# Sharing two PSUM accumulators between the first and second CIN contractions, with a reordered step schedule

A Trainium2 kernel in raw Bass, reviewed for correctness before it was run.

## The reference

~~~python
import numpy as np
import jax
import jax.numpy as jnp
def _softmax(x, axis=-1):
    return jax.nn.softmax(x, axis=axis)
def _gelu(x):
    return jax.nn.gelu(x, approximate=True)
def _silu(x):
    return jax.nn.silu(x)
def _sigmoid(x):
    return jax.nn.sigmoid(x)
def _layernorm(x, axis=-1, eps=1e-05):
    m = jnp.mean(x, axis=axis, keepdims=True)
    v = jnp.var(x, axis=axis, keepdims=True)
    return (x - m) / jnp.sqrt(v + eps)
def _scatter_add(tgt, idx, src, axis=0):
    return tgt.at[idx].add(src)
def _segment_sum(src, seg, n):
    return jax.ops.segment_sum(src, seg, n)
kernel_name = 'mk_rec_standalone_d1_rec_r8_aa93ec'
def setup_inputs(seed: int=0):
    np.random.seed(seed)
    _w = jnp.asarray
    def _rec_inputs():
        import jax
        import jax.numpy as jnp
        _rk = jax.random.key(seed)
        r_dense = -0.000171701 + 0.999137 * jax.random.normal(jax.random.fold_in(_rk, 1), (2048, 13), jnp.float32)
        r_sparse = jnp.stack([jax.random.randint(jax.random.fold_in(jax.random.fold_in(_rk, 2), 0), (2048,), 0, 9998, jnp.int32), jax.random.randint(jax.random.fold_in(jax.random.fold_in(_rk, 2), 1), (2048,), 2, 1250, jnp.int32), jax.random.randint(jax.random.fold_in(jax.random.fold_in(_rk, 2), 2), (2048,), 9, 9998, jnp.int32), jax.random.randint(jax.random.fold_in(jax.random.fold_in(_rk, 2), 3), (2048,), 2, 9995, jnp.int32), jax.random.randint(jax.random.fold_in(jax.random.fold_in(_rk, 2), 4), (2048,), 1, 9995, jnp.int32), jax.random.randint(jax.random.fold_in(jax.random.fold_in(_rk, 2), 5), (2048,), 1, 1250, jnp.int32), jax.random.randint(jax.random.fold_in(jax.random.fold_in(_rk, 2), 6), (2048,), 0, 9999, jnp.int32), jax.random.randint(jax.random.fold_in(jax.random.fold_in(_rk, 2), 7), (2048,), 0, 1250, jnp.int32), jax.random.randint(jax.random.fold_in(jax.random.fold_in(_rk, 2), 8), (2048,), 5, 9997, jnp.int32), jax.random.randint(jax.random.fold_in(jax.random.fold_in(_rk, 2), 9), (2048,), 1, 9999, jnp.int32), jax.random.randint(jax.random.fold_in(jax.random.fold_in(_rk, 2), 10), (2048,), 1, 9995, jnp.int32), jax.random.randint(jax.random.fold_in(jax.random.fold_in(_rk, 2), 11), (2048,), 2, 9997, jnp.int32), jax.random.randint(jax.random.fold_in(jax.random.fold_in(_rk, 2), 12), (2048,), 1, 9999, jnp.int32), jax.random.randint(jax.random.fold_in(jax.random.fold_in(_rk, 2), 13), (2048,), 2, 9995, jnp.int32), jax.random.randint(jax.random.fold_in(jax.random.fold_in(_rk, 2), 14), (2048,), 6, 1250, jnp.int32), jax.random.randint(jax.random.fold_in(jax.random.fold_in(_rk, 2), 15), (2048,), 0, 1250, jnp.int32), jax.random.randint(jax.random.fold_in(jax.random.fold_in(_rk, 2), 16), (2048,), 1, 9997, jnp.int32), jax.random.randint(jax.random.fold_in(jax.random.fold_in(_rk, 2), 17), (2048,), 2, 9996, jnp.int32), jax.random.randint(jax.random.fold_in(jax.random.fold_in(_rk, 2), 18), (2048,), 4, 1250, jnp.int32), jax.random.randint(jax.random.fold_in(jax.random.fold_in(_rk, 2), 19), (2048,), 3, 9993, jnp.int32), jax.random.randint(jax.random.fold_in(jax.random.fold_in(_rk, 2), 20), (2048,), 2, 9993, jnp.int32), jax.random.randint(jax.random.fold_in(jax.random.fold_in(_rk, 2), 21), (2048,), 2, 1250, jnp.int32), jax.random.randint(jax.random.fold_in(jax.random.fold_in(_rk, 2), 22), (2048,), 6, 1250, jnp.int32), jax.random.randint(jax.random.fold_in(jax.random.fold_in(_rk, 2), 23), (2048,), 0, 9999, jnp.int32), jax.random.randint(jax.random.fold_in(jax.random.fold_in(_rk, 2), 24), (2048,), 4, 9999, jnp.int32), jax.random.randint(jax.random.fold_in(jax.random.fold_in(_rk, 2), 25), (2048,), 0, 9999, jnp.int32)], axis=1)
        return (r_dense, r_sparse)
    r_dense, r_sparse = _rec_inputs()
    def _L0_rec_setup():
        import jax, jax.numpy as jnp
        import numpy as np
        B, M, V, E, ND = (512, 26, 1250, 32, 13)
        CIN_LAYERS = (128, 128)
        DEEP = (1024, 512, 256)
        DEEP_IN = M * E + ND
        CIN_CORES = sum((h - h // 2 for h in CIN_LAYERS))
        def _xdeepfm(sparse, dense, tables, lin_sparse_w, lin_dense_w, conv1_w, conv1_b, conv2_w, conv2_b, cin_w, cin_b, W1, b1, W2, b2, W3, b3, deep_w, deep_b, bias):
            feat_idx = jnp.arange(M)
            emb = tables[feat_idx, sparse]
            linear_out = lin_sparse_w[feat_idx, sparse].sum(-1) + dense @ lin_dense_w
            x0 = emb
            xk = emb
            res = []
            for w, bb in ((conv1_w, conv1_b), (conv2_w, conv2_b)):
                h = xk.shape[1]
                hp = jnp.einsum('bhd,bmd->bhmd', xk, x0).reshape(-1, h * M, E)
                xn = jax.nn.sigmoid(jnp.einsum('oi,bid->bod', w, hp) + bb[None, :, None])
                half = xn.shape[1] // 2
                xk = xn[:, :half]
                res.append(xn[:, half:])
            cin_feat = jnp.concatenate(res, axis=1).sum(-1)
            cin_out = (cin_feat @ cin_w + cin_b)[:, 0]
            deep_x = jnp.concatenate([emb.reshape(-1, M * E), dense], axis=-1)
            h1 = jnp.tanh(deep_x @ W1 + b1)
            h2 = jnp.tanh(h1 @ W2 + b2)
            h3 = jnp.tanh(h2 @ W3 + b3)
            deep_out = (h3 @ deep_w + deep_b)[:, 0]
            return linear_out + cin_out + deep_out + bias[0]
        key = jax.random.key(seed)
        ks = jax.random.split(key, 20)
        def n(k, shp, s=0.05):
            return jax.random.normal(k, shp, dtype=jnp.float32) * s
        inp = {}
        inp['sparse'] = jax.random.randint(ks[0], (B, M), 0, V)
        inp['dense'] = jax.random.normal(ks[1], (B, ND), dtype=jnp.float32)
        inp['tables'] = n(ks[2], (M, V, E))
        inp['lin_sparse_w'] = n(ks[3], (M, V))
        inp['lin_dense_w'] = n(ks[4], (ND,))
        inp['conv1_w'] = n(ks[5], (CIN_LAYERS[0], M * M))
        inp['conv1_b'] = jnp.zeros((CIN_LAYERS[0],), jnp.float32)
        inp['conv2_w'] = n(ks[6], (CIN_LAYERS[1], CIN_LAYERS[0] // 2 * M))
        inp['conv2_b'] = jnp.zeros((CIN_LAYERS[1],), jnp.float32)
        inp['cin_w'] = n(ks[7], (CIN_CORES, 1))
        inp['cin_b'] = jnp.zeros((1,), jnp.float32)
        dims = [DEEP_IN] + list(DEEP)
        inp['W1'] = n(ks[8], (dims[0], dims[1]))
        inp['b1'] = jnp.zeros((dims[1],), jnp.float32)
        inp['W2'] = n(ks[9], (dims[1], dims[2]))
        inp['b2'] = jnp.zeros((dims[2],), jnp.float32)
        inp['W3'] = n(ks[10], (dims[2], dims[3]))
        inp['b3'] = jnp.zeros((dims[3],), jnp.float32)
        inp['deep_w'] = n(ks[11], (dims[3], 1))
        inp['deep_b'] = jnp.zeros((1,), jnp.float32)
        inp['bias'] = jnp.zeros((1,), jnp.float32)
        return inp
    _L0_rec_all = _L0_rec_setup()
    _L0_rec_in = {k: v for k, v in _L0_rec_all.items() if k in ('tables', 'lin_sparse_w', 'lin_dense_w', 'conv1_w', 'conv1_b', 'conv2_w', 'conv2_b', 'cin_w', 'cin_b', 'W1', 'b1', 'W2', 'b2', 'W3', 'b3', 'deep_w', 'deep_b', 'bias')}
    del _L0_rec_all
    return {'r_dense': r_dense, 'r_sparse': r_sparse, 'L0_rec_tables': _L0_rec_in['tables'], 'L0_rec_lin_sparse_w': _L0_rec_in['lin_sparse_w'], 'L0_rec_lin_dense_w': _L0_rec_in['lin_dense_w'], 'L0_rec_conv1_w': _L0_rec_in['conv1_w'], 'L0_rec_conv1_b': _L0_rec_in['conv1_b'], 'L0_rec_conv2_w': _L0_rec_in['conv2_w'], 'L0_rec_conv2_b': _L0_rec_in['conv2_b'], 'L0_rec_cin_w': _L0_rec_in['cin_w'], 'L0_rec_cin_b': _L0_rec_in['cin_b'], 'L0_rec_W1': _L0_rec_in['W1'], 'L0_rec_b1': _L0_rec_in['b1'], 'L0_rec_W2': _L0_rec_in['W2'], 'L0_rec_b2': _L0_rec_in['b2'], 'L0_rec_W3': _L0_rec_in['W3'], 'L0_rec_b3': _L0_rec_in['b3'], 'L0_rec_deep_w': _L0_rec_in['deep_w'], 'L0_rec_deep_b': _L0_rec_in['deep_b'], 'L0_rec_bias': _L0_rec_in['bias']}
def reference(r_dense, r_sparse, L0_rec_tables, L0_rec_lin_sparse_w, L0_rec_lin_dense_w, L0_rec_conv1_w, L0_rec_conv1_b, L0_rec_conv2_w, L0_rec_conv2_b, L0_rec_cin_w, L0_rec_cin_b, L0_rec_W1, L0_rec_b1, L0_rec_W2, L0_rec_b2, L0_rec_W3, L0_rec_b3, L0_rec_deep_w, L0_rec_deep_b, L0_rec_bias):
    import jax
    import jax.numpy as jnp
    def _L0_rec_ref(sparse, dense, tables, lin_sparse_w, lin_dense_w, conv1_w, conv1_b, conv2_w, conv2_b, cin_w, cin_b, W1, b1, W2, b2, W3, b3, deep_w, deep_b, bias):
        import jax, jax.numpy as jnp
        import numpy as np
        B, M, V, E, ND = (512, 26, 1250, 32, 13)
        CIN_LAYERS = (128, 128)
        DEEP = (1024, 512, 256)
        DEEP_IN = M * E + ND
        CIN_CORES = sum((h - h // 2 for h in CIN_LAYERS))
        def _xdeepfm(sparse, dense, tables, lin_sparse_w, lin_dense_w, conv1_w, conv1_b, conv2_w, conv2_b, cin_w, cin_b, W1, b1, W2, b2, W3, b3, deep_w, deep_b, bias):
            feat_idx = jnp.arange(M)
            emb = tables[feat_idx, sparse]
            linear_out = lin_sparse_w[feat_idx, sparse].sum(-1) + dense @ lin_dense_w
            x0 = emb
            xk = emb
            res = []
            for w, bb in ((conv1_w, conv1_b), (conv2_w, conv2_b)):
                h = xk.shape[1]
                hp = jnp.einsum('bhd,bmd->bhmd', xk, x0).reshape(-1, h * M, E)
                xn = jax.nn.sigmoid(jnp.einsum('oi,bid->bod', w, hp) + bb[None, :, None])
                half = xn.shape[1] // 2
                xk = xn[:, :half]
                res.append(xn[:, half:])
            cin_feat = jnp.concatenate(res, axis=1).sum(-1)
            cin_out = (cin_feat @ cin_w + cin_b)[:, 0]
            deep_x = jnp.concatenate([emb.reshape(-1, M * E), dense], axis=-1)
            h1 = jnp.tanh(deep_x @ W1 + b1)
            h2 = jnp.tanh(h1 @ W2 + b2)
            h3 = jnp.tanh(h2 @ W3 + b3)
            deep_out = (h3 @ deep_w + deep_b)[:, 0]
            return linear_out + cin_out + deep_out + bias[0]
        return _xdeepfm(sparse, dense, tables, lin_sparse_w, lin_dense_w, conv1_w, conv1_b, conv2_w, conv2_b, cin_w, cin_b, W1, b1, W2, b2, W3, b3, deep_w, deep_b, bias)
    y = _L0_rec_ref(r_sparse, r_dense, L0_rec_tables, L0_rec_lin_sparse_w, L0_rec_lin_dense_w, L0_rec_conv1_w, L0_rec_conv1_b, L0_rec_conv2_w, L0_rec_conv2_b, L0_rec_cin_w, L0_rec_cin_b, L0_rec_W1, L0_rec_b1, L0_rec_W2, L0_rec_b2, L0_rec_W3, L0_rec_b3, L0_rec_deep_w, L0_rec_deep_b, L0_rec_bias)
    return y
_drawn_inputs = setup_inputs
def setup_inputs(seed=0):
    import zlib
    import numpy as np
    out = dict(_drawn_inputs(seed))
    spreads = {'L0_rec_conv1_b': (0.0, 0.408),
     'L0_rec_conv2_b': (0.0, 0.344),
     'L0_rec_b1': (0.0, 0.8),
     'L0_rec_b2': (0.0, 0.8),
     'L0_rec_b3': (0.0, 0.8)}
    factors = {'r_dense': 3.433,
     'L0_rec_tables': 8.0,
     'L0_rec_lin_sparse_w': 4.042,
     'L0_rec_lin_dense_w': 4.359,
     'L0_rec_conv1_w': 8.0,
     'L0_rec_conv2_w': 8.0,
     'L0_rec_W1': 2.692,
     'L0_rec_W3': 3.826,
     'L0_rec_deep_w': 2.855}
    for name, (base, spread) in spreads.items():
        noise = np.random.default_rng([zlib.crc32(name.encode()), seed]).standard_normal(out[name].shape)
        drawn = base * np.exp(spread * noise) if base else spread * noise
        out[name] = jnp.asarray(drawn.astype(out[name].dtype))
    for name, factor in factors.items():
        out[name] = (out[name] * factor).astype(out[name].dtype)
    return out
~~~

## The kernel before

This version passed the check below.

Parts that the change does not touch are left out, as marked.

~~~python
from contextlib import ExitStack
import numpy as np
import concourse.bass as bass
from concourse import mybir
F32 = mybir.dt.float32
F32R = mybir.dt.float32r
I32 = mybir.dt.int32
ALU = mybir.AluOpType
ACT = mybir.ActivationFunctionType
AX_X = mybir.AxisListType.X
P = 128
B, M, V, D, ND = 2048, 26, 1250, 32, 13
ROW = D + 1
TILES = B // P
STEP_D = 8
STEPS = D // STEP_D
Q = STEP_D // 2
COLS = STEP_D * P
CHUNK = 512
H = 64
PAIRS = M // 2
K1 = 3
NU = PAIRS + K1
F1N, F2N, F3N = 1024, 512, 256
KD = 7
DEEP_ROWS = M * ROW + ND
LAST_E = M * ROW - (KD - 1) * P
LAST_K = LAST_E + ND
X_LOADS = 2 * (KD + 1)
X_LOADED_AT = range(F1N // P, F1N // P + 4)
GROUPS = B // CHUNK
QUARTER = P // 4
PAIR_ROWS = ((1, slice(QUARTER, 3 * QUARTER)), (0, slice(0, QUARTER)), (0, slice(3 * QUARTER, P)))
def second_of_pair(p):
    return int(QUARTER <= p < 3 * QUARTER)
ACCS = [(0, m) for m in range(F1N // P)] + [(1, m) for m in range(F2N // P)] + [(2, m) for m in range(F3N // P)]
LAYER_ROWS = (KD, F1N // P, F2N // P)
HIDDEN = (F1N + F2N) // P
assert len(ACCS) % 2 == 0
PER_GROUP = 16
ORDER = [0, 1, 2, 3, 8, 4, 5, 6, 9, 7, 10, 11, 12]
BY_PE = (3, 4, 9, 10)
assert sorted(ORDER) == list(range(PAIRS))
COPIED = ((0,), (1, 2), (5, 6), (7, 8), (11, 12))
BY_DMA = tuple(n for ns in COPIED for n in ns)
assert sorted(BY_PE + BY_DMA) == list(range(PAIRS))
STEP_WORK = (
    ("fill", (("K", 0), ("K", 1), ("K", 2))),
    ("of_last", (8, 9, 10)),
    ("fill", (("D", 0), ("D", 1))),
    ("of_last", (11, 12)),
    ("first", 0),
    ("fill", (3, 4)),
    ("of_this", (0, 1, 2)),
    ("first", 1),
    ("fill", (9, 10)),
    ("of_this", (3, 4, 5, 6, 7)),
)
LEFT = tuple(n for kind, what in STEP_WORK if kind == "of_last" for n in what)
DEEP_PARTS = range(0, 3), range(3, KD - 1), range(KD - 1, KD)
TURNS = (0,), (1, 2)
SLOTS = 3
PRO_FILLS = 6
DUMPS = 2
HALF_DUMPS = 3
DEEP_STEP = 1
def step_fills(sl, ahead):
    fills = [use for kind, what in STEP_WORK if kind == "fill" for use in what]
    if ahead == 0 and sl == STEPS - 1:
        fills = [use for use in fills if not is_k(use)]
    if ahead == 0 or sl != DEEP_STEP:
        fills = [use for use in fills if not is_d(use)]
    return fills
def is_k(use):
    return isinstance(use, tuple) and use[0] == "K"
def is_d(use):
    return isinstance(use, tuple) and use[0] == "D"
def is_product(use):
    return isinstance(use, int)
def group_of(n):
    return int(2 * ORDER[n] >= PER_GROUP)
assert all(group_of(n) != group_of(n + 1) for n in BY_PE if n + 1 in BY_PE)
def fill_at(sl, use, ahead):
    return sum(len(step_fills(i, ahead)) for i in range(sl)) + step_fills(sl, ahead).index(use)
def before(place, ahead):
    past = [(-1, use) for use in step_fills(STEPS - 1, 1)]
    here = [(sl, use) for sl in range(STEPS) for use in step_fills(sl, ahead)]
    return (past + here)[len(past) + place - SLOTS]
TILE_FILLS = sum(len(step_fills(sl, 1)) for sl in range(STEPS))
assert TILE_FILLS % SLOTS == 0 and PRO_FILLS % SLOTS == 0
AHEAD = 5, 12, 19
assert AHEAD[-1] <= M
ROW_LOADS = 4
FIRST_FIELDS = range(0, 12), range(12, 24), range(24, M)
# ... lines 95 to 103 left out
def build(nc, table, sparse, dense_t, lin_dense, pair_a, pair_b, diag_ab, w2rows, conv1_b, conv2_b,
          cin_w, scalars, W1, b1, W2, b2, W3, b3, deep_w, select, ident_f, out):
    with ExitStack() as ctx:
        def sb(name, shape, dt=F32):
            return ctx.enter_context(nc.sbuf_tensor(name, shape, dt))
        def pb(name, shape, dt=F32):
            return ctx.enter_context(nc.psum_tensor(name, shape, dt))
        def sem(name):
            return ctx.enter_context(nc.semaphore(name))
# ... lines 113 to 134 left out
        IDX_N = TILES * M
# ... lines 136 to 140 left out
        w1a = at_start(K1 * P, 3 * IDX_N, "p (k o) -> p k o", k=K1)
        w1b = at_start(K1 * P, 3 * IDX_N + K1 * P, "p (k o) -> p k o", k=K1)
        cin = ExitStack()
        def sc(name, shape, dt=F32):
            return cin.enter_context(nc.sbuf_tensor(name, shape, dt))
        idx_all = sc("idx_all", [P, TILES, M], I32)
        idx_stage = sc("idx_stage", [P, M], I32)
        emb = sc("emb", [P, M, ROW])
        deep_t = sc("deep_t", [P, KD, P])
        deep_halves = sc("deep_halves", [P, 2, KD, P], F32R)
        sel = sc("sel", [P, NU, P], F32R)
        w1s = sc("w1s", [P, K1, P])
        w2s = sc("w2s", [P, PAIRS, H])
        sq = [sc(f"sq{k}", [P, COLS]) for k in range(K1)]
        hp = [sc(f"hp{i}", [P, COLS]) for i in range(len(BY_PE))]
        xb_all = sc("xb", [P, len(BY_DMA) * COLS])
# ... lines 157 to 160 left out
        dense_lo = [xb[7 + i][0:ND, :].bitcast(F32R) for i in range(2)]
        x0t = [sc(f"x0t{i}", [P, CHUNK], F32R) for i in range(STEPS)]
        xk = [sc(f"xk{i}", [P, COLS]) for i in range(2)]
        r1 = sc("r1", [P, STEPS + 1, CHUNK])
        r2 = sc("r2", [P, STEPS + 1, CHUNK])
        cin.close()
        w_hi.append(sb("w_hi1", [P, F1N // P, P], F32R))
        w_lo.append(sb("w_lo1", [P, F1N // P, P], F32R))
        h_raw = [sb(f"h_raw{i}", [P, CHUNK]) for i in range(2)]
        h_hi = sb("h_hi", [P, HIDDEN, CHUNK], F32R)
        h_lo = sb("h_lo", [P, HIDDEN, CHUNK], F32R)
        h3 = sb("h3", [P, F3N // P, B])
        bc = [pb(f"bc{i}", [P, COLS]) for i in range(SLOTS)]
        xn = pb("xn", [P, CHUNK])
        y2 = pb("y2", [P, CHUNK])
        x0_rows = nc.dram_tensor("x0_rows", (TILES, M * ROW, P), F32, kind="Internal").ap()
        dense_halves = nc.dram_tensor("dense_halves", (2, ND, B), F32, kind="Internal").ap()
        x0_halves = nc.dram_tensor("x0_halves", (TILES, 2, M * ROW, P), F32, kind="Internal").ap()
        idx_loaded = [sem(f"idx_loaded{i}") for i in range(2)]
        ident_loaded = sem("ident_loaded")
        sel_loaded = sem("sel_loaded")
        w1_loaded = sem("w1_loaded")
        w2_loaded = sem("w2_loaded")
        deep_loaded = sem("deep_loaded")
        end_loaded = sem("end_loaded")
        w_loaded = [sem(f"w_loaded{i}") for i in range(2)]
        iota_done = sem("iota_done")
# ... lines 188 to 197 left out
        gathered = sem("gathered")
        lin_done = sem("lin_done")
        x0_loaded = [sem(f"x0_loaded{i}") for i in range(2)]
        deep_rounded = sem("deep_rounded")
# ... lines 202 to 213 left out
        xk_made = sem("xk_made")
        xn_read = sem("xn_read")
        y2_read = sem("y2_read")
        r1_step = sem("r1_step")
        r2_step = sem("r2_step")
# ... lines 219 to 228 left out
        out_ready = sem("out_ready")
        row_ready = sem("row_ready")
        stored = sem("stored")
        ALL_STEPS = TILES * STEPS
        def filled_by(t, sl, use, ahead):
            return t * TILE_FILLS + (PRO_FILLS + fill_at(sl, use, ahead) + 1)
        def slot_of(sl, use, ahead):
            return fill_at(sl, use, ahead) % SLOTS
        def squared_by(s, k):
            return s * K1 + (K1 + k + 1)
        def multiplied_by(s, n):
            return s * PAIRS + (n + 1)
        def contracted_by(s, n):
            return s * PAIRS + (n + 1)
        def k_contracted_by(s, c):
            return s * 2 + (2 + c + 1)
        def product(n):
            return hp[BY_PE.index(n)] if n in BY_PE else xb[BY_DMA.index(n)]
        GATHERED = 16 * M
        DEEP_N = len(DEEP_PARTS)
        FOLDS = 2
        SUMS = STEPS - 1 + FOLDS
        def over_tiles(eng, tile):
            tile(0, True, 2)
            with eng.Fori(1, TILES - 2) as t:
                tile(t, False, 2)
            tile(TILES - 2, False, 1)
            tile(TILES - 1, False, 0)
        N_ACC = len(ACCS)
        def over_groups(eng, group):
            group(0, True, False)
            with eng.Fori(1, GROUPS - 1) as g:
                group(g, False, False)
            group(GROUPS - 1, False, True)
        def rows_of(ks):
            return slice(0, LAST_E if ks[-1] == KD - 1 else P)
        def x_tile(k):
            return slice(0, LAST_K if k == KD - 1 else P)
        def weights_by(g, a):
            return g * (16 * N_ACC // 2) + 16 * (a // 2 + 1)
        block = ctx.enter_context(nc.Block())
        IDENT_LOADED, SEL_LOADED, W1_LOADED, W2_LOADED, DEEP_LOADED, END_LOADED = 16, 32, 64, 48, 64, 112
        FIRST_HALVES, FIRST_ROWS = 80, 48
        def load_rows(eng, t, sl, c):
            first = sl * STEP_D + c * Q
            for half in range(2):
                rows = x0_halves[bass.ds(t, 1), half, :, :].rearrange("t (m e) b -> (t m) e b", e=ROW)
                start = H * c + half
                eng.dma_start(x0t[sl][start:start + 2 * M:2, :].bitcast(F32),
                              rows[:, first:first + Q, :].rearrange("m d b -> m (d b)")).then_inc(x0_loaded[sl % 2], 16)
        W1_STEPS = 6
        @block.sync
        def _(sp):
            idx = sparse.rearrange("(t p) m -> p t m", p=P)
            for i, ts in enumerate((slice(0, 1), slice(1, TILES))):
                sp.dma_start(raw_idx[:, ts, :], idx[:, ts, :]).then_inc(idx_loaded[i], 16)
            sp.dma_start(idf[:, :], ident_f).then_inc(ident_loaded, 16)
            for i in range(2):
                half = slice(i * NU // 2, (i + 1) * NU // 2)
                sp.dma_start(hp[i][:, :].rearrange("p (u o) -> p u o", o=P), select[:, half, :]).then_inc(sel_loaded, 16)
            for dst, src in ((bias1[:, :], conv1_b.rearrange("(p o) -> p o", o=1)), (w1a, pair_a), (w1b, pair_b),
                             (diag_w, diag_ab)):
                sp.dma_start(dst, src).then_inc(w1_loaded, 16)
            sp.dma_start(w2s[:, :, :], w2rows).then_inc(w2_loaded, 16)
            for c in range(2):
                sp.dma_start(bias2[H * c:H * c + H, :], conv2_b[H:2 * H].rearrange("(p o) -> p o", o=1)).then_inc(w2_loaded, 16)
            for dst, src in ((dense_rows[:, :], dense_t),
                             (bd1[:, :], b1), (bd2[:, :], b2), (bd3[:, :], b3)):
                sp.dma_start(dst, src).then_inc(deep_loaded, 16)
            for dst, src in ((wdo[:, :], deep_w),
                             (cw1[0:H, :], cin_w[0:H, :]), (cw1[H:P, :], cin_w[0:H, :]),
# ... lines 300 to 302 left out
                             (sc3[:, :], scalars)):
                sp.dma_start(dst, src).then_inc(end_loaded, 16)
            def load_weights(a):
                layer, m = ACCS[a]
# ... lines 307 to 310 left out
            for i in range(2):
                cols = slice(i * COLS, (i + 1) * COLS)
                sp.dma_start(dense_halves[0, :, cols], dense_hi[i].bitcast(F32)).then_inc(dense_dumped, 16)
                sp.dma_start(dense_halves[1, :, cols], dense_lo[i].bitcast(F32)).then_inc(dense_dumped, 16)
            def hold():
                sp.sem_inc(sp_held, 1)
# ... lines 317 to 348 left out
            def load_x(g, part, parts):
# ... lines 350 to 357 left out
                for dst, src in loads[part * X_LOADS // parts:(part + 1) * X_LOADS // parts]:
                    sp.dma_start(dst, src).then_inc(x_loaded, 16)
            def spread_by_dma(t, sl, i):
                ns = COPIED[i]
                at = BY_DMA.index(ns[0])
                fields = x0_rows[bass.ds(t, 1), :, :].rearrange("t (m e) b -> t m e b", e=ROW)
                for f, parts in PAIR_ROWS:
# ... lines 365 to 367 left out
                    dst = xb_all[parts, at * COLS:(at + len(ns)) * COLS].rearrange("p (m c) -> p m c", c=COLS)
                    sp.dma_start(dst, rows).then_inc(spread[i], 16)
            def tile(t, is_first, ahead):
                for sl in range(STEPS):
# ... lines 372 to 409 left out
            over_groups(sp, deep_group)
            sp.wait_ge(row_ready, 1)
            sp.dma_start(out.rearrange("(g n) -> g n", n=CHUNK),
                         orow[0:32 * (GROUPS - 1) + 1:32, :]).then_inc(stored, 16)
            sp.wait_ge(stored, 16)
        @block.gpsimd
        def _(pool):
            nc.gpsimd.iota(field_base, [[0, TILES], [V, M]], base=0, channel_multiplier=0).then_inc(iota_done, 1)
            for x in x0t:
                nc.gpsimd.memset(x[:, :].bitcast(F32), 0.0).then_inc(pads_cleared, 1)
# ... lines 420 to 448 left out
            def free_emb(t, dense_turned):
                pool.wait_ge(filled, dense_turned)
                pool.wait_ge(lin_done, t + 1)
                stage(t + 1)
            def tile(t, is_first, ahead):
# ... lines 454 to 482 left out
        def _(dve):
# ... lines 484 to 502 left out
            nc.vector.tensor_reduce(diag, diag_w.rearrange("p (o m) -> p o m", o=P), AX_X, ALU.add).then_inc(w1_step, 1)
            nc.vector.tensor_tensor(w1s[:, :, :], w1a, w1b, ALU.add).then_inc(w1_step, 1)
            dve.wait_ge(w1_step, 2)
            nc.vector.tensor_scalar(w1s[:, :, :], w1s[:, :, :], 0.5, None, ALU.mult).then_inc(w1_step, 1)
            dve.wait_ge(w1_step, 3)
            nc.vector.tensor_scalar(diag, diag, -0.5, None, ALU.mult).then_inc(w1_step, 1)
            dve.wait_ge(w1_step, 4)
            nc.vector.tensor_scalar(w1s[0:M, 0, :], w1s[0:M, 0, :], 4.0, None, ALU.mult).then_inc(w1_step, 1)
            dve.wait_ge(w1_step, 5)
            nc.vector.tensor_tensor(w1s[0:M, 0, :], w1s[0:M, 0, :], diag, ALU.add).then_inc(w1_step, 1)
            dve.wait_ge(end_loaded, END_LOADED)
            nc.vector.tensor_reduce(bias_out[:, :], sc3[:, :], AX_X, ALU.add).then_inc(bias_summed, 1)
            def sum_linear(t):
                nc.vector.tensor_reduce(lin_sum[:, bass.ds(t, 1)], emb[:, 0:M, D], AX_X, ALU.add).then_inc(lin_done, 1)
            def lower_deep(ks):
                rows, ks = rows_of(ks), slice(ks[0], ks[-1] + 1)
                nc.vector.tensor_tensor(deep_halves[rows, 1, ks, :], deep_t[rows, ks, :],
                                        deep_halves[rows, 0, ks, :], ALU.subtract).then_inc(deep_lowered, 1)
            def lower_w(g, a):
                dve.wait_ge(w_high, g * N_ACC + (a + 1))
# ... lines 523 to 558 left out
            over_tiles(dve, tile)
            dve.wait_ge(r1_step, TILES * SUMS)
            dve.wait_ge(r2_step, TILES * SUMS)
            def deep_group(g, is_first, is_last):
                for a in range(N_ACC):
                    if not (is_last and a == N_ACC - 1):
                        lower_w(g, a + 1)
                    if a < HIDDEN:
                        dve.wait_ge(h_high, g * HIDDEN + (a + 1))
                        nc.vector.tensor_tensor(h_lo[:, a, :], h_raw[a % 2][:, :], h_hi[:, a, :], ALU.subtract).then_inc(h_low, 1)
            over_groups(dve, deep_group)
        @block.tensor
        def _(pe):
            def turn_deep(slot, ks):
                rows = emb[:, :, :].rearrange("p m e -> p (m e)")
                for at, k in enumerate(ks):
                    n = min(P, M * ROW - k * P)
                    last = nc.tensor.transpose(bc[slot][0:n, at * P:(at + 1) * P], rows[:, k * P:k * P + n], idf[:, :])
                last.then_inc(filled, 1)
            def spread_pair(n, slot, x):
                for c in range(2):
                    first = H * c + (H // 2) * group_of(n)
                    rows = slice(first, first + H // 2)
                    last = nc.tensor.matmul(bc[slot][:, c * CHUNK:(c + 1) * CHUNK], sel[rows, ORDER[n], :], x[rows, :],
                                            start=True, stop=True)
                last.then_inc(filled, 1)
            def spread_sum(k, slot, x):
                for c in range(2):
                    rows = slice(H * c, H * c + H)
                    last = nc.tensor.matmul(bc[slot][:, c * CHUNK:(c + 1) * CHUNK], sel[rows, PAIRS + k, :], x[rows, :],
                                            start=True, stop=True)
                last.then_inc(filled, 1)
            def contract_k(c):
                cols = slice(c * CHUNK, (c + 1) * CHUNK)
                for k in range(K1):
                    last = nc.tensor.matmul(xn[:, :], w1s[:, k, :], sq[k][:, cols], start=(k == 0), stop=(k == K1 - 1))
                last.then_inc(k_contracted, 1)
            def contract(n):
                src = product(n)
                for c in range(2):
                    last = nc.tensor.matmul(y2[H * c:H * c + H, :], w2s[:, ORDER[n], :], src[:, c * CHUNK:(c + 1) * CHUNK],
                                            start=(n == 0), stop=(n == PAIRS - 1))
                last.then_inc(contracted, 1)
            def slot_free(t, sl, use, is_first, ahead):
                place = fill_at(sl, use, ahead)
                if is_first and place < SLOTS:
                    pe.wait_ge(squared, place + 1)
                    return
                at, held = before(place, ahead)
                s = t * STEPS + at
                if is_product(held):
                    pe.wait_ge(multiplied, multiplied_by(s, held))
                elif is_k(held):
                    pe.wait_ge(squared, squared_by(s, held[1]))
                else:
                    pe.wait_ge(deep_rounded, t * DEEP_N + (DEEP_N + TURNS[held[1]][-1] + 1))
            def fill(t, sl, use, ahead):
                slot = slot_of(sl, use, ahead)
                s = t * STEPS + sl
                if is_product(use):
                    spread_pair(use, slot, x0t[sl])
                elif is_k(use):
                    if use[1] == 0:
                        pe.wait_ge(x0_loaded[(sl + 1) % 2], (t * (STEPS // 2) + ((sl + 1) // 2 + 1)) * (16 * ROW_LOADS))
# ... lines 623 to 626 left out
                    turn_deep(slot, [k for part in TURNS[use[1]] for k in DEEP_PARTS[part]])
            pe.wait_ge(ident_loaded, IDENT_LOADED)
            for i, ks in enumerate(DEEP_PARTS):
                pe.wait_ge(first_gathered[i], 16 * len(FIRST_FIELDS[i]))
                turn_deep(i, ks)
            pe.wait_ge(sel_rounded, 2)
            pe.wait_ge(x0_loaded[0], 16 * ROW_LOADS)
            for k in range(K1):
                pe.wait_ge(deep_rounded, k + 1)
                spread_sum(k, k, x0t[0])
            pe.wait_ge(w1_step, W1_STEPS)
            pe.wait_ge(squared, K1)
            contract_k(0)
            pe.wait_ge(xn_read, 1)
            contract_k(1)
            pe.wait_ge(w2_loaded, W2_LOADED)
            def add_term(w, x, start=False, stop=False):
                for g in range(GROUPS):
                    last = nc.tensor.matmul(xn[32 * g:32 * g + 1, 0:CHUNK], w, x[:, g * CHUNK:(g + 1) * CHUNK],
                                            start=start, stop=stop, skip_group_check=True)
                return last
            def add_linear():
                for c in range(CHUNK // P):
                    for g in range(GROUPS):
                        t = g * (CHUNK // P) + c
                        nc.tensor.matmul(xn[32 * g:32 * g + 1, c * P:(c + 1) * P], lin_sum[:, t:t + 1], idf[:, :],
                                         start=False, stop=False, skip_group_check=True)
            def tile(t, is_first, ahead):
                for sl in range(STEPS):
                    s = t * STEPS + sl
                    start = is_first and sl == 0
                    final = ahead == 0 and sl == STEPS - 1
                    there = step_fills(sl, ahead)
                    for kind, what in STEP_WORK:
                        if kind == "fill":
                            uses = [use for use in what if use in there]
                            for use in uses:
                                if not is_d(use):
                                    slot_free(t, sl, use, is_first, ahead)
                            for use in uses:
                                if is_d(use):
                                    slot_free(t, sl, use, is_first, ahead)
                                fill(t, sl, use, ahead)
                        elif kind == "of_last" and not start:
                            for n in what:
                                pe.wait_ge(multiplied, multiplied_by(s - 1, n))
                                contract(n)
                            if final and what[-1] == PAIRS - 1:
                                pe.wait_ge(xn_read, ALL_STEPS * 2)
                                pe.wait_ge(end_loaded, END_LOADED)
                                pe.wait_ge(lin_done, TILES)
                                add_term(cwd[:, :], dense_rows, start=True)
                                add_linear()
                        elif kind == "of_this":
                            if what[0] == 0 and not start:
                                pe.wait_ge(y2_read, s)
                            for n in what:
                                pe.wait_ge(multiplied, multiplied_by(s, n))
                                contract(n)
                        elif kind == "first" and not final:
                            if what == 0:
                                pe.wait_ge(squared, squared_by(s, K1 - 1))
                            pe.wait_ge(xn_read, s * 2 + (2 + what))
                            contract_k(what)
                    if final:
                        pe.wait_ge(r1_step, TILES * SUMS)
                        add_term(cw1[:, :], sum1)
                        for n in LEFT:
                            pe.wait_ge(multiplied, multiplied_by(s, n))
                            contract(n)
            over_tiles(pe, tile)
            def deep_group(g, is_first, is_last):
                for a, (layer, m) in enumerate(ACCS):
                    pe.wait_ge(w_high, g * N_ACC + (a + 1))
                    pe.wait_ge(w_low, g * N_ACC + (a + 1))
                    if not (is_first and a < 2):
                        pe.wait_ge(act_done, g * N_ACC + (a - 1))
                    rows = LAYER_ROWS[layer]
                    for k in range(rows):
                        part = x_tile(k) if layer == 0 else slice(0, P)
                        if layer == 0:
                            hi, lo, at = x_hi, x_lo, k
# ... lines 709 to 715 left out
                        for i, (w, x) in enumerate(((w_hi, hi), (w_lo, hi), (w_hi, lo))):
                            last = nc.tensor.matmul(bc[a % 2][:, 0:CHUNK], w[a % 2][part, k, :], x[part, at, :],
                                                    start=(k == 0 and i == 0), stop=(k == rows - 1 and i == 2))
                    last.then_inc(acc_ready, 1)
            over_groups(pe, deep_group)
            pe.wait_ge(r2_step, TILES * SUMS)
            add_term(cw2[:, :], sum2)
            pe.wait_ge(act_done, GROUPS * N_ACC)
            for k in range(F3N // P):
                last = add_term(wdo[:, k:k + 1], h3[:, k, :], stop=(k == F3N // P - 1))
            last.then_inc(out_ready, 1)
        @block.scalar
        def _(act):
# ... lines 729 to 733 left out
            for i in range(2):
                nc.scalar.activation(dense_hi[i], dense_rows[:, i * COLS:(i + 1) * COLS], ACT.Copy).then_inc(dense_rounded, 1)
            act.wait_ge(w1_loaded, W1_LOADED)
            nc.scalar.activation(xk[0][:, 0:1], bias1[:, :], ACT.Sigmoid)
            def upper_w(g, a):
                act.wait_ge(w_loaded[a % 2], weights_by(g, a))
                ks = slice(0, LAYER_ROWS[ACCS[a % N_ACC][0]])
                nc.scalar.activation(w_hi[a % 2][:, ks, :], w_raw[a % 2][:, ks, :], ACT.Copy).then_inc(w_high, 1)
            upper_w(0, 0)
            def turned_deep(slot, part, first_k):
                ks = DEEP_PARTS[part]
                rows = rows_of(ks)
                at = (ks[0] - first_k) * P
                src = bc[slot][rows, at:at + len(ks) * P].rearrange("p (k b) -> p k b", b=P)
                nc.scalar.activation(deep_t[rows, ks[0]:ks[-1] + 1, :], src, ACT.Copy).then_inc(deep_copied, 1)
                nc.scalar.activation(deep_halves[rows, 0, ks[0]:ks[-1] + 1, :], src, ACT.Copy).then_inc(deep_rounded, 1)
            def square(k, slot):
                nc.scalar.activation(sq[k][:, :], bc[slot][:, :], ACT.Square).then_inc(squared, 1)
            def read_xn(slot, sl, c):
                cols = slice(c * CHUNK, (c + 1) * CHUNK)
                nc.scalar.activation(xk[slot][0:H, cols], xn[0:H, :], ACT.Sigmoid, bias=bias1[0:H, :])
                nc.scalar.activation(xk[slot][H:P, cols], xn[0:H, :], ACT.Sigmoid, bias=bias1[0:H, :]).then_inc(xk_made, 1)
                nc.scalar.activation(r1[H * c:H * c + H, sl, :], xn[H:P, :], ACT.Sigmoid, bias=bias1[H:P, :]).then_inc(xn_read, 1)
            def read_y2(s, sl):
                act.wait_ge(contracted, s * PAIRS + PAIRS)
                nc.scalar.activation(r2[:, sl, :], y2[:, :], ACT.Sigmoid, bias=bias2[:, :]).then_inc(y2_read, 1)
            act.wait_ge(ident_loaded, IDENT_LOADED)
            for i in range(DEEP_N):
                act.wait_ge(filled, i + 1)
                turned_deep(i, i, DEEP_PARTS[i][0])
            act.wait_ge(first_halves, FIRST_HALVES)
            act.sem_inc(act_held, 1)
            for sl in range(2):
                load_rows(act, 0, sl, 1)
            for k in range(K1):
                act.wait_ge(filled, 3 + k + 1)
                square(k, k)
            for c in range(2):
# ... lines 772 to 774 left out
            def tile(t, is_first, ahead):
                for sl in range(STEPS):
# ... lines 777 to 779 left out
                    for kind, what in STEP_WORK:
                        if kind == "fill":
                            for use in what:
                                if is_k(use) and use in there:
                                    act.wait_ge(filled, filled_by(t, sl, use, ahead))
                                    act.wait_ge(k_contracted, k_contracted_by(s - 1, 1))
                                    square(use[1], slot_of(sl, use, ahead))
                                if is_d(use) and use in there:
# ... lines 788 to 791 left out
                                        else:
                                            act.wait_ge(dumped, t * (16 * DUMPS))
                                            act.wait_ge(halves_dumped, t * (16 * HALF_DUMPS))
                                    for part in TURNS[use[1]]:
                                        turned_deep(slot_of(sl, use, ahead), part, DEEP_PARTS[TURNS[use[1]][0]][0])
                        elif kind == "of_last" and what[-1] == PAIRS - 1 and not start:
                            if sl == 1 and not is_first:
                                act.wait_ge(r2_step, t * SUMS - (SUMS - 1))
                            if sl == STEPS - 1 and not is_first:
                                act.wait_ge(r2_step, t * SUMS - (SUMS - (STEPS - 1)))
                            read_y2(s - 1, (sl - 1) % STEPS)
                        elif kind == "first" and ("K", 0) in there:
                            if what == 1 and (sl < 2 or ahead > 0):
                                if sl == 2:
                                    act.wait_ge(halves_dumped, t * (16 * HALF_DUMPS) + 16 * HALF_DUMPS)
                                    act.sem_inc(act_held, 1)
                                for c in range(2):
                                    load_rows(act, t + (sl + 2) // STEPS, (sl + 2) % STEPS, c)
                            act.wait_ge(k_contracted, k_contracted_by(s, what))
                            if what == 0:
                                act.wait_ge(multiplied, s * PAIRS + 1)
                                if sl == STEPS - 1:
                                    act.wait_ge(r1_step, t * SUMS + 1)
                                if sl == 1 and not is_first:
                                    act.wait_ge(r1_step, t * SUMS - (SUMS - (STEPS - 1)))
                            read_xn((sl + 1) % 2, (sl + 1) % STEPS, what)
            over_tiles(act, tile)
            read_y2(ALL_STEPS - 1, STEPS - 1)
            act.wait_ge(r1_step, TILES * SUMS)
            act.wait_ge(r2_step, TILES * SUMS)
            def deep_group(g, is_first, is_last):
                for a, (layer, m) in enumerate(ACCS):
                    base = g * N_ACC
                    if not (is_last and a == N_ACC - 1):
                        if not (is_first and a == 0):
                            act.wait_ge(acc_ready, base + a)
                        upper_w(g, a + 1)
                    act.wait_ge(acc_ready, base + (a + 1))
                    bias = (bd1, bd2, bd3)[layer][:, m:m + 1]
                    if a >= HIDDEN:
                        nc.scalar.activation(h3[:, m, bass.ds(g * CHUNK, CHUNK)], bc[a % 2][:, 0:CHUNK], ACT.Tanh,
                                             bias=bias).then_inc(act_done, 1)
                    else:
                        if not (is_first and a < 2):
                            act.wait_ge(h_low, g * HIDDEN + (a - 1))
                        nc.scalar.activation(h_raw[a % 2][:, :], bc[a % 2][:, 0:CHUNK], ACT.Tanh, bias=bias).then_inc(act_done, 1)
                        act.wait_ge(act_done, base + (a + 1))
                        nc.scalar.activation(h_hi[:, a, :], h_raw[a % 2][:, :], ACT.Copy).then_inc(h_high, 1)
            over_groups(act, deep_group)
            act.wait_ge(bias_summed, 1)
            act.wait_ge(out_ready, 1)
            rows = slice(0, 32 * (GROUPS - 1) + 1)
            nc.scalar.activation(orow[rows, :], xn[rows, :], ACT.Identity, bias=bias_out[rows, :]).then_inc(row_ready, 1)
def kernel(r_dense, r_sparse, L0_rec_tables, L0_rec_lin_sparse_w, L0_rec_lin_dense_w, L0_rec_conv1_w,
           L0_rec_conv1_b, L0_rec_conv2_w, L0_rec_conv2_b, L0_rec_cin_w, L0_rec_cin_b, L0_rec_W1, L0_rec_b1,
           L0_rec_W2, L0_rec_b2, L0_rec_W3, L0_rec_b3, L0_rec_deep_w, L0_rec_deep_b, L0_rec_bias):
    import concourse.bacc as _bacc
    from concourse import mybir as _mybir
    from concourse.bass_utils import run_bass_kernel_spmd as _run
    f = np.asarray
    table = np.concatenate([f(L0_rec_tables).reshape(M * V, D), f(L0_rec_lin_sparse_w).reshape(M * V, 1)], axis=1)
    conv1 = f(L0_rec_conv1_w)
    w1t = np.concatenate([conv1.T, np.zeros((1, P), np.float32)])
    row_a = np.full((P, K1), M * M)
    row_b = np.full((P, K1), M * M)
    select = np.zeros((2, 2, PER_GROUP, 2, NU, P), np.float32)
    for (k, p), (h, m) in feature_pairs().items():
# ... lines 859 to 861 left out
        for field in (h, m):
            select[:, field // PER_GROUP, field % PER_GROUP, :, PAIRS + k, p] = 1
    for j in range(PAIRS):
        for p in range(P):
            field = 2 * j + second_of_pair(p)
            select[:, field // PER_GROUP, field % PER_GROUP, :, j, p] = 1
    by_field = conv1.reshape(P, M, M)
    by_pair = f(L0_rec_conv2_w)[H:].reshape(H, H, PAIRS, 2)
    w2 = np.stack([by_pair[:, p % H, :, second_of_pair(p)].T for p in range(P)])
    deep1 = np.zeros((KD * P, F1N), np.float32)
    deep1[:M * ROW].reshape(M, ROW, F1N)[:, :D] = f(L0_rec_W1)[:M * D].reshape(M, D, F1N)
    deep1[M * ROW:DEEP_ROWS] = f(L0_rec_W1)[M * D:]
    def by_tile(w):
        return w.reshape(-1, P, w.shape[1] // P, P).transpose(2, 1, 0, 3)
    ins = {
        "table": table, "sparse": f(r_sparse), "dense_t": f(r_dense).T, "lin_dense": f(L0_rec_lin_dense_w),
# ... lines 878 to 881 left out
        "scalars": np.tile(np.concatenate([f(L0_rec_cin_b), f(L0_rec_deep_b), f(L0_rec_bias)]), (P, 1)),
# ... lines 883 to 888 left out
    for name, a in ins.items():
        a = np.ascontiguousarray(a)
        arrays[name] = a
        args.append(nc.dram_tensor(name, a.shape, _mybir.dt.from_np(a.dtype), kind="ExternalInput").ap())
    args.append(nc.dram_tensor("result", (B,), _mybir.dt.float32, kind="ExternalOutput").ap())
# ... lines 894 to 897 left out
~~~

## The change

The change replaces the dedicated accumulators `xn` and `y2` with two banks `acc[0]` and `acc[1]` that swap roles every step. The two halves of the first-layer contraction go to different banks, so TensorE can issue `contract_k(1)` after `contract_k(0)` without waiting for ScalarE to empty the bank of half 0 in between. The second-layer sum of a step then takes over the bank whose first half has been read. The fills of pairs 3 and 4 and the row loads move earlier, and the final output terms accumulate in the bank that is free in the last step.

~~~diff
--- before.py
+++ after.py
@@ -48,14 +48,13 @@
     ("fill", (("K", 0), ("K", 1), ("K", 2))),
     ("of_last", (8, 9, 10)),
     ("fill", (("D", 0), ("D", 1))),
     ("of_last", (11, 12)),
+    ("fill", (3, 4)),
     ("first", 0),
-    ("fill", (3, 4)),
-    ("of_this", (0, 1, 2)),
     ("first", 1),
     ("fill", (9, 10)),
-    ("of_this", (3, 4, 5, 6, 7)),
+    ("of_this", (0, 1, 2, 3, 4, 5, 6, 7)),
 )
 LEFT = tuple(n for kind, what in STEP_WORK if kind == "of_last" for n in what)
 DEEP_PARTS = range(0, 3), range(3, KD - 1), range(KD - 1, KD)
 TURNS = (0,), (1, 2)
@@ -170,10 +169,10 @@
         h_hi = sb("h_hi", [P, HIDDEN, CHUNK], F32R)
         h_lo = sb("h_lo", [P, HIDDEN, CHUNK], F32R)
         h3 = sb("h3", [P, F3N // P, B])
         bc = [pb(f"bc{i}", [P, COLS]) for i in range(SLOTS)]
-        xn = pb("xn", [P, CHUNK])
-        y2 = pb("y2", [P, CHUNK])
+        acc = [pb(f"acc{i}", [P, CHUNK]) for i in range(2)]
+        terms = acc[(STEPS - 2) % 2]
         x0_rows = nc.dram_tensor("x0_rows", (TILES, M * ROW, P), F32, kind="Internal").ap()
         dense_halves = nc.dram_tensor("dense_halves", (2, ND, B), F32, kind="Internal").ap()
         x0_halves = nc.dram_tensor("x0_halves", (TILES, 2, M * ROW, P), F32, kind="Internal").ap()
         idx_loaded = [sem(f"idx_loaded{i}") for i in range(2)]
@@ -241,8 +240,10 @@
         def contracted_by(s, n):
             return s * PAIRS + (n + 1)
         def k_contracted_by(s, c):
             return s * 2 + (2 + c + 1)
+        def first_acc(sl, c):
+            return acc[(sl + c) % 2]
         def product(n):
             return hp[BY_PE.index(n)] if n in BY_PE else xb[BY_DMA.index(n)]
         GATHERED = 16 * M
         DEEP_N = len(DEEP_PARTS)
@@ -587,17 +588,17 @@
                     rows = slice(H * c, H * c + H)
                     last = nc.tensor.matmul(bc[slot][:, c * CHUNK:(c + 1) * CHUNK], sel[rows, PAIRS + k, :], x[rows, :],
                                             start=True, stop=True)
                 last.then_inc(filled, 1)
-            def contract_k(c):
+            def contract_k(c, acc_k):
                 cols = slice(c * CHUNK, (c + 1) * CHUNK)
                 for k in range(K1):
-                    last = nc.tensor.matmul(xn[:, :], w1s[:, k, :], sq[k][:, cols], start=(k == 0), stop=(k == K1 - 1))
+                    last = nc.tensor.matmul(acc_k[:, :], w1s[:, k, :], sq[k][:, cols], start=(k == 0), stop=(k == K1 - 1))
                 last.then_inc(k_contracted, 1)
-            def contract(n):
+            def contract(n, acc_y):
                 src = product(n)
                 for c in range(2):
-                    last = nc.tensor.matmul(y2[H * c:H * c + H, :], w2s[:, ORDER[n], :], src[:, c * CHUNK:(c + 1) * CHUNK],
+                    last = nc.tensor.matmul(acc_y[H * c:H * c + H, :], w2s[:, ORDER[n], :], src[:, c * CHUNK:(c + 1) * CHUNK],
                                             start=(n == 0), stop=(n == PAIRS - 1))
                 last.then_inc(contracted, 1)
             def slot_free(t, sl, use, is_first, ahead):
                 place = fill_at(sl, use, ahead)
@@ -635,22 +636,21 @@
                 pe.wait_ge(deep_rounded, k + 1)
                 spread_sum(k, k, x0t[0])
             pe.wait_ge(w1_step, W1_STEPS)
             pe.wait_ge(squared, K1)
-            contract_k(0)
-            pe.wait_ge(xn_read, 1)
-            contract_k(1)
+            for c in range(2):
+                contract_k(c, first_acc(-1, c))
             pe.wait_ge(w2_loaded, W2_LOADED)
             def add_term(w, x, start=False, stop=False):
                 for g in range(GROUPS):
-                    last = nc.tensor.matmul(xn[32 * g:32 * g + 1, 0:CHUNK], w, x[:, g * CHUNK:(g + 1) * CHUNK],
+                    last = nc.tensor.matmul(terms[32 * g:32 * g + 1, 0:CHUNK], w, x[:, g * CHUNK:(g + 1) * CHUNK],
                                             start=start, stop=stop, skip_group_check=True)
                 return last
             def add_linear():
                 for c in range(CHUNK // P):
                     for g in range(GROUPS):
                         t = g * (CHUNK // P) + c
-                        nc.tensor.matmul(xn[32 * g:32 * g + 1, c * P:(c + 1) * P], lin_sum[:, t:t + 1], idf[:, :],
+                        nc.tensor.matmul(terms[32 * g:32 * g + 1, c * P:(c + 1) * P], lin_sum[:, t:t + 1], idf[:, :],
                                          start=False, stop=False, skip_group_check=True)
             def tile(t, is_first, ahead):
                 for sl in range(STEPS):
                     s = t * STEPS + sl
@@ -669,32 +669,34 @@
                                 fill(t, sl, use, ahead)
                         elif kind == "of_last" and not start:
                             for n in what:
                                 pe.wait_ge(multiplied, multiplied_by(s - 1, n))
-                                contract(n)
-                            if final and what[-1] == PAIRS - 1:
-                                pe.wait_ge(xn_read, ALL_STEPS * 2)
-                                pe.wait_ge(end_loaded, END_LOADED)
-                                pe.wait_ge(lin_done, TILES)
-                                add_term(cwd[:, :], dense_rows, start=True)
-                                add_linear()
+                                contract(n, acc[(sl - 1) % 2])
                         elif kind == "of_this":
-                            if what[0] == 0 and not start:
-                                pe.wait_ge(y2_read, s)
+                            if what[0] == 0 and not final:
+                                pe.wait_ge(xn_read, s * 2 + 3)
                             for n in what:
                                 pe.wait_ge(multiplied, multiplied_by(s, n))
-                                contract(n)
+                                contract(n, acc[sl % 2])
                         elif kind == "first" and not final:
                             if what == 0:
                                 pe.wait_ge(squared, squared_by(s, K1 - 1))
-                            pe.wait_ge(xn_read, s * 2 + (2 + what))
-                            contract_k(what)
+                            if what == 0:
+                                pe.wait_ge(xn_read, s * 2 + 2)
+                            elif not start:
+                                pe.wait_ge(y2_read, s)
+                            contract_k(what, first_acc(sl, what))
                     if final:
+                        pe.wait_ge(y2_read, s)
+                        pe.wait_ge(end_loaded, END_LOADED)
+                        pe.wait_ge(lin_done, TILES)
+                        add_term(cwd[:, :], dense_rows, start=True)
+                        add_linear()
                         pe.wait_ge(r1_step, TILES * SUMS)
                         add_term(cw1[:, :], sum1)
                         for n in LEFT:
                             pe.wait_ge(multiplied, multiplied_by(s, n))
-                            contract(n)
+                            contract(n, acc[sl % 2])
             over_tiles(pe, tile)
             def deep_group(g, is_first, is_last):
                 for a, (layer, m) in enumerate(ACCS):
                     pe.wait_ge(w_high, g * N_ACC + (a + 1))
@@ -749,15 +751,16 @@
                 nc.scalar.activation(deep_halves[rows, 0, ks[0]:ks[-1] + 1, :], src, ACT.Copy).then_inc(deep_rounded, 1)
             def square(k, slot):
                 nc.scalar.activation(sq[k][:, :], bc[slot][:, :], ACT.Square).then_inc(squared, 1)
             def read_xn(slot, sl, c):
+                xn = first_acc(sl - 1, c)
                 cols = slice(c * CHUNK, (c + 1) * CHUNK)
                 nc.scalar.activation(xk[slot][0:H, cols], xn[0:H, :], ACT.Sigmoid, bias=bias1[0:H, :])
                 nc.scalar.activation(xk[slot][H:P, cols], xn[0:H, :], ACT.Sigmoid, bias=bias1[0:H, :]).then_inc(xk_made, 1)
                 nc.scalar.activation(r1[H * c:H * c + H, sl, :], xn[H:P, :], ACT.Sigmoid, bias=bias1[H:P, :]).then_inc(xn_read, 1)
             def read_y2(s, sl):
                 act.wait_ge(contracted, s * PAIRS + PAIRS)
-                nc.scalar.activation(r2[:, sl, :], y2[:, :], ACT.Sigmoid, bias=bias2[:, :]).then_inc(y2_read, 1)
+                nc.scalar.activation(r2[:, sl, :], acc[sl % 2][:, :], ACT.Sigmoid, bias=bias2[:, :]).then_inc(y2_read, 1)
             act.wait_ge(ident_loaded, IDENT_LOADED)
             for i in range(DEEP_N):
                 act.wait_ge(filled, i + 1)
                 turned_deep(i, i, DEEP_PARTS[i][0])
@@ -800,9 +803,9 @@
                             if sl == STEPS - 1 and not is_first:
                                 act.wait_ge(r2_step, t * SUMS - (SUMS - (STEPS - 1)))
                             read_y2(s - 1, (sl - 1) % STEPS)
                         elif kind == "first" and ("K", 0) in there:
-                            if what == 1 and (sl < 2 or ahead > 0):
+                            if what == 0 and (sl < 2 or ahead > 0):
                                 if sl == 2:
                                     act.wait_ge(halves_dumped, t * (16 * HALF_DUMPS) + 16 * HALF_DUMPS)
                                     act.sem_inc(act_held, 1)
                                 for c in range(2):
@@ -840,9 +843,9 @@
             over_groups(act, deep_group)
             act.wait_ge(bias_summed, 1)
             act.wait_ge(out_ready, 1)
             rows = slice(0, 32 * (GROUPS - 1) + 1)
-            nc.scalar.activation(orow[rows, :], xn[rows, :], ACT.Identity, bias=bias_out[rows, :]).then_inc(row_ready, 1)
+            nc.scalar.activation(orow[rows, :], terms[rows, :], ACT.Identity, bias=bias_out[rows, :]).then_inc(row_ready, 1)
 def kernel(r_dense, r_sparse, L0_rec_tables, L0_rec_lin_sparse_w, L0_rec_lin_dense_w, L0_rec_conv1_w,
            L0_rec_conv1_b, L0_rec_conv2_w, L0_rec_conv2_b, L0_rec_cin_w, L0_rec_cin_b, L0_rec_W1, L0_rec_b1,
            L0_rec_W2, L0_rec_b2, L0_rec_W3, L0_rec_b3, L0_rec_deep_w, L0_rec_deep_b, L0_rec_bias):
     import concourse.bacc as _bacc
~~~

## The check

The check is the build for the chip, then a run in the instruction-level simulator with its race detector on. The run must end, and the outputs must be finite and agree with the reference within bounds. The ways it can end:

A. it passes
B. a data race: two accesses to the same memory (SBUF, PSUM or DRAM) that nothing orders, a PSUM bank conflict among them
C. a semaphore race: a wait that different increments can meet, or an increment or clear that is not ordered with a wait and can change what the wait sees
D. deadlock or hang: instructions wait on each other for ever, whether the build finds the cycle, the simulator stops, or the run times out
E. NaN or inf turns up in an output or on the way
F. wrong values: finite, but they differ from the reference by more than the check allows
G. a read of memory that was never written or still holds another tile's data, or an access out of bounds
H. the build refuses the kernel: no space, an operand or instruction that the hardware rules do not allow, or a check of the builder such as low-precision accumulation
I. the chip stops the program with an error

## The review, before the run

**Bank roles.** `first_acc(sl, c)` is `acc[(sl + c) % 2]`. In step s, half 0 goes to `acc[sl%2]` and half 1 to the other bank. The second-layer sum goes to `acc[sl%2]` and is finished in the next step through `acc[(sl - 1) % 2]`. `STEPS` is 4, so the parity carries across tiles and through the `Fori`. `read_xn` uses `first_acc(sl - 1, c)` with `sl` already advanced. At sl=3 it gets argument 0, hence `acc[(c-1)%2]`, which matches the writer. The prologue writes and reads `acc[1]`, then `acc[0]`.

**Ordinary steps.**
- `contract_k(0)` overwrites the bank of step s-1's half 1. The prologue gives 2 `xn_read` and each step 2 more, so `xn_read >= s*2 + 2` covers that read. Safe.
- `contract_k(1)` overwrites the bank of step s-1's second-layer sum, and `y2_read >= s` covers it. At s=0 the earlier wait for 2 covers both prologue reads. Safe.
- `of_this` overwrites step s's half 0, and `xn_read >= s*2 + 3` covers it. Safe.
- Pairs 8–12 continue the same bank before `contract_k(1)` restarts it. Safe.

**Last step, s = 63, sl = 3.** `contract_k` is skipped, and its wait `s*2 + 2` goes with it. The `of_this` wait is also skipped by `not final`; 2s+3 = 129 could never arrive, since the total is 128. `contract(0, acc[1])` then starts a new sum with `start=True`. The last user of `acc[1]` was half 1 of step 62, which `read_xn` reads with three activations.
- The second activation increments `xk_made`. The third, into `r1`, reads `xn[H:P]` and only then raises `xn_read` to 128.
- TensorE last waited for `xn_read >= 2*62+3 = 127`.
- In step 63 it waits on `multiplied` only. The slots for 3, 4, 9 and 10 are held by products, because the K and D fills are gone.
- `multiplied` needs `xk_made`, which precedes the third activation on ScalarE.
- `pe.wait_ge(y2_read, s)` would order it, but it stands after the whole `STEP_WORK` loop. The old `xn_read, ALL_STEPS * 2` wait was removed.

So the ScalarE read of `acc[1][H:P]` and the TensorE write to the same partitions have no visible order. The PSUM page of the Trainium skill says such accesses to one bank and quadrant must be guarded by a semaphore.

A VectorE wait on `xn_read` before product 0 could close this. The VectorE tile body is not shown, but products need only `xk`. ScalarE's separate `r1_step` waits and `dve.wait_ge(r1_step, TILES * SUMS)` suggest the r1 sums run elsewhere, or at least not ahead of product 0. In time the read ends long before the write, so values should be right, but a detector that follows ordering will object.

**Output terms.** `terms` is `acc[0]`, last read by `read_y2(62)`. `y2_read >= 63` covers this. `LEFT` goes to `acc[1]`. Safe.

**Deadlock.** `step_fills` keeps its order, so slots and fill counts are unchanged. The slot waits for 3 and 4 need squares or deep copies that come earlier, and in the last step products of step 62. Product 0 of a step does not need that step's `of_this`.

One new chain exists: at sl=2 ScalarE now waits for `halves_dumped` before `read_xn(0)`, and `of_this` needs that read. It would hang if the sync queue placed those dumps behind a `contracted` wait of the same step. Dumps belonging to `DEEP_STEP = 1` make that unlikely.

**Row loads.** `x0t[(sl+2)%4]` was last read in step s-2. ScalarE has already waited for step s's K fills, so the earlier issue is safe, and so is reuse of `x0_loaded`.

**Numerics.** Products, order of addition and dtypes are unchanged.

Least trusted: `if what[0] == 0 and not final`.

A 17%, B 66%, C 2%, D 10%, E 1%, F 2%, G 1%, H 1%, I 0%

Forecast: B

## The result

The version failed with a data race.

~~~text
PsumBankConflict: PSUM bank conflict (core 0): PE WRITE(acc1) and the earlier Activation READ(acc1) both use PSUM bank 7, partitions 64-95, and nothing orders them: the earlier instruction is Activation instruction #992 and engine PE is only synchronized with Activation instructions through #991. Two engines may not access one 2048-byte PSUM bank within the same 32-partition quadrant at the same time, reads included and whether or not their bytes overlap (here partitions 64-127 on Activation and 64-127 on PE): the bank is one single-ported RAM per partition and the hardware does not arbitrate. On trn2 the NEFF runs to completion and NRT reports TRAINIUM_NC_ERROR_TYPE_PSUM_COLLISION (NRT_EXEC_COMPLETED_WITH_ERR, code 1004), a colliding read can return corrupted data and a colliding Activation or DVE write is mostly dropped; measured for every pairing of a PE write, an Activation read or write and a DVE read or write in one block, clean across quadrants and across banks. Order the two with a semaphore wait, or put them on different banks. (neuron-cc's scheduler fences such pairs, in a pass concourse does not run; Tile serializes the accesses to each PSUM bank.)
Prior Instruction I-5615 : ACT Activation out=[dt.float32@r1_set+165376:[[2560, 64], [1, 512]]] in=[dt.float32@acc1_set+32768:[[512, 64], [1, 512]], dt.float32@bias1_set+64:[[1, 64], [1, 1]], 1, 0] func=ActivationFunctionType.Sigmoid  update:S[xn_read]++1
Current Instruction I-3779 :  PE Matmult out=[dt.float32@acc1_set+32768:[[512, 64], [1, 512]]] in=[dt.float32@xb_set+512:[[9216, 128], [1, 512]], dt.float32@w2s_set:[[832, 128], [1, 64]]] start_tensor_calc=True stop_tensor_calc=False tile_size=(128, 64) tile_position=(0, 64)  update:S[contracted]++1
~~~

## The repair

A later version passed the same check. Against the failing version:

~~~diff
--- before.py
+++ after.py
@@ -666,20 +666,20 @@
                             for use in uses:
                                 if is_d(use):
                                     slot_free(t, sl, use, is_first, ahead)
                                 fill(t, sl, use, ahead)
                         elif kind == "of_last" and not start:
                             for n in what:
                                 pe.wait_ge(multiplied, multiplied_by(s - 1, n))
                                 contract(n, acc[(sl - 1) % 2])
                         elif kind == "of_this":
-                            if what[0] == 0 and not final:
-                                pe.wait_ge(xn_read, s * 2 + 3)
+                            if what[0] == 0:
+                                pe.wait_ge(xn_read, s * 2 + (2 if final else 3))
                             for n in what:
                                 pe.wait_ge(multiplied, multiplied_by(s, n))
                                 contract(n, acc[sl % 2])
                         elif kind == "first" and not final:
                             if what == 0:
                                 pe.wait_ge(squared, squared_by(s, K1 - 1))
                             if what == 0:
                                 pe.wait_ge(xn_read, s * 2 + 2)
                             elif not start:
~~~

## Why

**The instructions.** The Activation writes `r1_set+165376`. `r1` has a row of 5 × 512 = 2560 elements, and 64 × 2560 = 163840, so the remainder is 1536 = 3 × 512. That is partition 64, slot 3: the third activation of `read_xn` for half 1, `sl` = 3, issued in loop step `sl` = 2. Its source is `first_acc(2, 1)`, which is `acc[1]`, rows `H:P`. It raises `xn_read`.

The matmul starts a group on `acc[1]` partitions 64–127. It uses weight block 0 and product columns from 512. That is `contract(0, acc[sl % 2])`, half `c` = 1, at an odd `sl`.

**The missing wait.** Every non-final step waits `xn_read >= s*2 + 3` before that write, which covers the read. The unguarded step is the final one, s = 63, `sl` = 3.

- `xn_read` counts 2 from the prologue and 2 for each of steps 0 to 62, so it ends at 128. The value 2·63 + 3 = 129 can never arrive, and the change skips the wait with `if what[0] == 0 and not final:`.
- In ordinary steps the earlier wait for 2s + 2 before `contract_k(0)` also covers this bank. It sits under `kind == "first" and not final`, so it is skipped too.
- TensorE's last `xn_read` wait is therefore 2·62 + 3 = 127, which covers half 0 of step 62. The read of `acc[1]` is number 128.
- `pe.wait_ge(y2_read, s)` would also have covered it, since ScalarE raises that count later, in step 63. In the final step, however, it stands after the whole `STEP_WORK` loop.

**Why the message names #991 and #992.** The second activation of `read_xn` raises `xk_made`; the third follows it. TensorE reaches `contract(0)` through `multiplied`, which fits synchronisation up to the second activation only. The chain runs through the code that makes the products, which is left out, so the link is inferred. Half `c` = 0 writes partitions 0–63, which only the first two activations read. Half `c` = 1 is the first write to meet the unordered read.

**What the change took away.** Before, the second-layer sum had its own bank `y2`, so `xn` reads could not meet it. There was also a final-step wait, `pe.wait_ge(xn_read, ALL_STEPS * 2)`, in the `of_last` branch ahead of `of_this`. Its value is 128, exactly what the shared bank needs. The change deleted it when the terms moved to `acc[0]`.

**The repair.** It has one change: the wait now runs in every step as `pe.wait_ge(xn_read, s * 2 + (2 if final else 3))`. In step 63 that is 128, which only the third activation of half 1 of step 62 completes. The value is reachable, because the matmuls feeding that read stand earlier in TensorE's order. For other steps the value is unchanged. This cures the fault: it adds the missing order and does not hide the accesses. The repaired version passed the check, so the remaining bank swapping, the earlier fills and the earlier row loads needed no change to pass it.

**Not settled.** The message does not print the loop step; the final step follows from the waits. It does not show whether the two accesses overlapped in simulated time, or what values would have come out.

## On a chip

The order is missing in the program itself, and the Trainium skill's PSUM page says that a TensorE write and a ScalarE read in one bank and quadrant at the same time raise the collision error (status 1004) and can return wrong read data, which here would corrupt the `r1` sums. Whether the two would overlap on a chip is not shown: the matmul waits for a product made after the second activation, so the read may usually be over by then, but no semaphore guarantees it.

## The review in hindsight

The forecast and the place were both right. The deciding step was to take the final step apart from the ordinary ones and put numbers on it: TensorE "last waited for `xn_read >= 2*62+3 = 127`", while the read of `acc[1]` is number 128. The review then checked the substitute path through `multiplied` and saw that `xk_made` is raised one activation too early, which agrees with the message's #991 and #992. It also named the line that the repair edits.

One sentence was stronger than its support: "In time the read ends long before the write, so values should be right". No durations were worked out, and the code that makes the product, which lies between the two, is left out. The forecast did not rest on it.

## What to carry to other kernels

When two uses that had separate PSUM banks are made to share one, list the last reader of each bank in every step and compare its semaphore count with the waits ahead of the next writer. Do this separately for the first and last trips, where a skipped branch takes its wait along with its work. If a wait is dropped because its value can never arrive, find the smaller value that the remaining work still needs. A semaphore raised by one instruction says nothing of the next one on the same engine, so check which instruction of a group carries the increment.
